# A change to a kernel

A Trainium2 kernel in raw Bass. Each change is traced through the code before it is run; then its result is given, and at the end why.

## The inputs

From the reference program:

~~~python
kernel_name = 'mk_audio_tower_d1_tok_audfeat768_r4_3a4d3a'
~~~

The reference program's inputs, by name, type and shape:

~~~text
x: float32 [8, 750, 192]
L0_tok_w_dw: float32 [192, 1, 7]
L0_tok_b_dw: float32 [192]
L0_tok_w_pw: float32 [192, 192, 1]
L0_tok_b_pw: float32 [192]
L0_tok_gamma: float32 [192]
L0_tok_beta: float32 [192]
L0_attn_w_qkv: float32 [192, 768]
L0_attn_temp: float32 [12, 1]
L0_attn_w_out: float32 [768, 192]
L0_attn_b_out: float32 [192]
L0_ffn_g1: float32 [192]
L0_ffn_b1: float32 [192]
L0_ffn_g2: float32 [192]
L0_ffn_b2: float32 [192]
L0_ffn_Wr: float32 [192]
L0_ffn_br: float32 []
L0_ffn_Wq: float32 [192, 192]
L0_ffn_bq: float32 [192]
L0_ffn_Wk: float32 [192, 192]
L0_ffn_bk: float32 [192]
L0_ffn_Wv: float32 [192, 192]
L0_ffn_bv: float32 [192]
L0_ffn_Wo: float32 [192, 192]
L0_ffn_bo: float32 [192]
L0_ffn_Wm: float32 [192, 192]
L0_ffn_bm: float32 [192]
L0_ffn_W1: float32 [192, 768]
L0_ffn_bf1: float32 [768]
L0_ffn_W2: float32 [768, 192]
L0_ffn_bf2: float32 [192]
~~~

## The kernel

This version passes the check below. Parts that the changes do not touch are left out, as marked.

~~~python
import concourse.bass as bass
from concourse import mybir
from contextlib import ExitStack
B, S, D, K = 8, 750, 192, 7
N = S // 2
P, T = 125, 3
C, CT = 96, 2
H1, IT = 12, 6
KF = N // 2 + 1
KL = D // 2 + 1
DV = D + 2
NE = N + 1
SEL = int(round(0.15 * N))
Q = 64
# ... lines 15 to 17 left out
        self.sem, self.per_batch = sem, per_batch
    def of(self, b, j=None):
        return self.sem, b * self.per_batch + (self.per_batch if j is None else j)
    def before(self, b, j=None):
        j = self.per_batch if j is None else j
        return self.sem, b * self.per_batch + (j - self.per_batch)
def audio_tower(nc, dram, out):
    fp32, bf16, fp32r = mybir.dt.float32, mybir.dt.bfloat16, mybir.dt.float32r
    ALU, ACT, AX = mybir.AluOpType, mybir.ActivationFunctionType, mybir.AxisListType
    with ExitStack() as ctx:
        def sb(name, shape, dt=fp32):
            return ctx.enter_context(nc.sbuf_tensor(name, shape, dt))
        def signal(name, per_batch=1):
            return Signal(ctx.enter_context(nc.semaphore(name)), per_batch)
# ... lines 32 to 36 left out
        ident = sb("ident_sb", [128, 128])
        rows = sb("rows_sb", [P, 8, D])
# ... lines 39 to 42 left out
        head_sel = sb("head_sel_sb", [128, IT, 128], fp32r)
# ... lines 44 to 54 stand in the diff
        fold = sb("fold_sb", [128, Q])
        later = sb("later_sb", [P, P])
        slot = sb("slot_sb", [Q, 1])
        w_1 = sb("w_1_sb", [128, 4, IT * 128], fp32r)
        b_1 = sb("b_1_sb", [128, IT])
# ... lines 60 to 66 stand in the diff
        n2T = sb("n2T", [128, 3, NE], fp32r)
# ... lines 68 to 79 left out
        ln1, ln2, ln3, ln5 = (norm_buffers(n) for n in (1, 2, 3, 5))
# ... lines 81 to 91 left out
        junk = sb("junk", [128, 2, NE])
        dots = sb("dots", [128, IT])
        natt = sb("natt", [128, IT])
# ... lines 95 to 113 stand in the diff
        psum_p = sb("psum_p", [128, IT])
        rsum_p = sb("rsum_p", [128, IT])
        probs = sb("probs", [128, IT, NE])
        head_sel32 = probs[:, :, 0:128]
        w_k32 = kT[:].rearrange("c t n -> c (t n)")[:, 0:CT * D].rearrange("c (t d) -> c t d", d=D)
        w_v32 = v[0:C + 1].rearrange("c t n -> c (t n)")[:, 0:CT * (D + 1)].rearrange("c (t d) -> c t d", d=D + 1)
        probsT = sb("probsT", [P, IT, T, 128])
        spreader = sb("spreader", [128, IT, 32])
# ... lines 122 to 130 stand in the diff
        w_1_32 = w_qkv32
# ... lines 132 to 134 left out
        yb = ctx.enter_context(nc.psum_tensor("yb", [128, 2, 512], fp32))
        zb = ctx.enter_context(nc.psum_tensor("zb", [128, 4, 512], fp32))
# ... lines 137 to 145 left out
        consts = signal("consts")
        pads, highs, lows = signal("pads"), signal("highs"), signal("lows")
# ... lines 148 to 163 left out
        hb_done, h1_done = signal("hb_done"), signal("h1_done", 2)
# ... lines 165 to 180 stand in the diff
        ql_ready, qmax_done, prob_done = signal("ql_ready", CT), signal("qmax_done", IT), signal("prob_done", IT)
# ... lines 182 to 184 left out
        ao_ready, att_done = signal("ao_ready"), signal("att_done")
        mix_ready, h2_done = signal("mix_ready", 2), signal("h2_done", 2)
# ... lines 187 to 193 left out
        def tok(t):
            return slice(P * t, P * (t + 1))
        def chan(c):
            return slice(C * c, C * (c + 1))
        def pieces(dst, name, cols=slice(None)):
            dst = dst if isinstance(dst, bass.AP) else dst[:]
            n = dst.shape[0]
            cut = n - n % 16
            src = dram[name]
            return [(dst[r0:r1, cols], src[r0:r1, cols]) for r0, r1 in ((0, cut), (cut, n)) if r1 > r0]
        firsts = pieces(w_pw, "w_pw") + pieces(dw[C:C + 1, 0, :], "ones_row")
        dfts = pieces(dft_n, "dft_n") + pieces(dft_d, "dft_d")
        norms = pieces(ident, "ident") + pieces(rows, "rows", slice(0, 2))
        qkvs = pieces(w_qkv32, "w_qkv")
# ... lines 208 to 216 stand in the diff
        def split_parts(k):
# ... lines 218 to 225 stand in the diff
            step(2, 1, 0, 3)
            with eng.Fori(3, B - 1) as i:
                step(i, i - 1, i - 2, i + 1)
# ... lines 229 to 234 stand in the diff
            return (zb[:, 0], zb[:, 1], yb[:, 0], yb[:, 1], zb[:, 0], zb[:, 1])[j]
        def first(b):
            return isinstance(b, int) and b == 0
# ... lines 238 to 240 left out
        def _(sp):
            sp.dma_start(w_dw[:], dram["w_dw"]).then_inc(taps_in.sem, 16)
            sp.dma_start(x_in[:], dram["x"][0]).then_inc(x_ready.sem, 16)
            for dst, src in firsts:
                sp.dma_start(dst, src).then_inc(first_in.sem, 16)
            for dst, src in dfts:
                sp.dma_start(dst, src).then_inc(dft_in.sem, 16)
            for dst, src in norms:
                sp.dma_start(dst, src).then_inc(norm_in.sem, 16)
# ... lines 250 to 279 left out
            for k, (t0, t1) in enumerate(((0, 2), (2, 3))):
                sp.wait_ge(*y_done.of(B - 1, k + 1))
                sp.dma_start(out[B - 1].rearrange("(t p) d -> p t d", p=P)[:, t0:t1], y_out[:, t0:t1, :]).then_inc(stored.sem, 16)
            sp.wait_ge(stored.sem, 16 * B + 16)
        @block.vector
# ... lines 285 to 291 stand in the diff
                for t in range(T):
                    ins = dve.bn_stats(buffers[0][:, t, :], src[:, t, :])
# ... lines 294 to 301 left out
            def plus_eps(buffers, ve):
                dve.tensor_scalar(buffers[2][:], buffers[1][:, :, 1], EPS, None, ALU.add).then_inc(ve.sem, 1)
            def depthwise(b, k0, k1):
# ... lines 305 to 310 left out
                for k in range(k0, k1):
                    for c in range(CT):
                        src = x_in[:, c, k:k + S]
# ... lines 314 to 320 left out
            def depthwise_first():
                dve.wait_ge(*x_ready.of(0))
                for t in range(T):
# ... lines 324 to 326 left out
                    for k in range(K):
                        for c in range(CT):
                            src, dst = x_in[:, c, k + f0:k + f1], dw[0:C, c, f0:f1]
# ... lines 330 to 336 left out
            def split_low(k):
                weight, high, low = split_parts(k)
                dve.wait_ge(highs.sem, 1 if k == 0 else WEIGHTS)
                dve.tensor_tensor(low, weight, high, ALU.subtract).then_inc(lows.sem, 1)
            def pool_pairs(b):
                if not first(b):
                    dve.wait_ge(*fa_ready.before(b))
                for t in range(T):
                    dve.wait_ge(*relu_done.of(b, t + 1))
                    src = frames(t)
# ... lines 347 to 388 left out
            def front_input(b):
                for c in range(CT):
                    dve.wait_ge(*xhT_high.of(b, c + 1))
                    stacked_low(c, xhT, xb).then_inc(xhT_done.sem, 1)
# ... lines 393 to 433 left out
            def scaled_weights(b):
# ... lines 435 to 441 left out
                dve.reciprocal(natt[:], natt[:]).then_inc(att_steps.sem, 1)
# ... lines 443 to 445 left out
            def third_norm(b):
                dve.wait_ge(*hb_done.of(b))
                for k, (t0, t1) in enumerate(((0, 2), (2, 3))):
                    dve.wait_ge(*o_ready.of(b, k + 1))
                    dve.tensor_tensor(res[:, t0:t1, :], xb[0:P, k, 0:D * (t1 - t0)].rearrange("p (t d) -> p t d", d=D),
                                      res[:, t0:t1, :], ALU.add).then_inc(h1_done.sem, 1)
# ... lines 452 to 454 left out
                var = ln3[1][:, :, 1]
                dve.tensor_scalar(ve34[:, 0, :], var, EPS, None, ALU.add)
                dve.tensor_scalar(ve34[:, 1, :], var, 1 + EPS, EPS * EPS, ALU.mult, ALU.add).then_inc(ve3.sem, 1)
# ... lines 458 to 470 stand in the diff
                    dve.wait_ge(*h2_done.before(b))
# ... lines 472 to 527 stand in the diff
                    dve.wait_ge(*ql_ready.before(b))
                for c in range(CT):
                    ins = dve.tensor_tensor(qb[:, c, :, :], zb[0:C, 3, Q * c:Q * c + Q].unsqueeze(1).to_broadcast([C, 2, Q]),
                                            q_mask[:].unsqueeze(2).to_broadcast([C, 2, Q]), ALU.mult)
                ins.then_inc(qb_done.sem, 1)
            def attention_max(b, j):
# ... lines 534 to 536 left out
                dve.tensor_reduce(nmax[:, j:j + 1], score_bank(j)[:, 0:N], AX.X, ALU.max, negate=True).then_inc(qmax_done.sem, 1)
            def attention_sum(b):
                dve.wait_ge(*prob_done.of(b))
                dve.reciprocal(rsum_p[:], psum_p[:]).then_inc(rsum_done.sem, 1)
# ... lines 541 to 543 left out
                dve.tensor_tensor(spreader[:], rsum_p[:].unsqueeze(2).to_broadcast([128, IT, 32]),
                                  pair[:].unsqueeze(1).to_broadcast([128, IT, 32]), ALU.mult).then_inc(spreader_done.sem, 1)
            def attention_context(b):
                dve.wait_ge(*cx0_done.of(b))
                odd = zb[0:C, 0, 0:4 * Q].rearrange("c (k a q) -> c k a q", k=CT, a=2)[:, :, 1, :]
                dve.scalar_tensor_tensor(out=cx1[:], in0=odd, scalar=parity[:, 1:2], in1=cx0[:],
                                         op0=ALU.mult, op1=ALU.add).then_inc(cx1_done.sem, 1)
# ... lines 551 to 556 left out
            def attention_out(b):
                dve.wait_ge(*ao_ready.of(b))
# ... lines 559 to 569 stand in the diff
                                      zed[:, t0:t1, :], ALU.add).then_inc(h2_done.sem, 1)
                dve.wait_ge(*h2_done.of(b))
                stats(h2, ln5, bn5)
# ... lines 573 to 576 left out
                for t in range(T):
                    dve.scalar_tensor_tensor(out=n2[:, t, :], in0=h2[:, t, :], scalar=ln5[1][:, t, 0:1], in1=rows[:, 5, :],
                                             op0=ALU.subtract, op1=ALU.mult).then_inc(n2t_done.sem, 1)
            def fifth_norm_end(b):
                dve.wait_ge(*rs5.of(b))
                for t in range(T):
                    dve.wait_ge(*n2t_done.of(b, t + 1))
                    dve.scalar_tensor_tensor(out=n2[:, t, :], in0=n2[:, t, :], scalar=ln5[3][:, t:t + 1], in1=rows[:, 6, :],
                                             op0=ALU.mult, op1=ALU.add).then_inc(n2_done.sem, 1)
# ... lines 586 to 589 left out
            def result(b, i):
                if i == 0:
                    dve.wait_ge(*h12_done.of(b))
                t0, t1 = ((0, 2), (2, 3))[i]
                dve.wait_ge(*w2_ready.of(b, i + 1))
                src = yb[0:P, i, 0:D * (t1 - t0)].rearrange("p (t d) -> p t d", d=D) if not ends(b) else zb[0:P, t0:t1, 0:D]
                dve.tensor_tensor(y_out[:, t0:t1, :], src,
                                  res_f[:, t0:t1, :], ALU.add).then_inc(y_done.sem, 1)
            def step(p, q, r, w):
                front, middle, last = p is not None, q is not None, r is not None
# ... lines 600 to 607 left out
# ... lines 608 to 627 stand in the diff
                    queries(q)
                if front:
                    front_input(p)
# ... lines 631 to 636 stand in the diff
# ... lines 637 to 640 left out
                if front:
                    token_norms(p)
                    if first(p):
                        dve.tensor_copy(head_sel[:], head_sel32).then_inc(consts.sem, 1)
# ... lines 645 to 680 left out
        def _(pool):
            pool.memset(half3[:], -0.5).then_inc(consts.sem, 1)
# ... lines 683 to 689 stand in the diff
            pool.memset(nT[C:C + 1, 1, 0, 0:N].bitcast(fp32), 0.0).then_inc(pads.sem, 1)
            pool.wait_ge(pads.sem, PADS)
            def power(b, out_, in_, ve, rs):
                pool.wait_ge(*ve.of(b))
                pool.tensor_tensor(out_[:], in_[:], half3[:] if len(in_.shape) == 3 else half3[:, 0, :], ALU.pow).then_inc(rs.sem, 1)
            def residual(b):
# ... lines 696 to 699 left out
                pool.tensor_tensor(res_f[:], res_q[:], h2[:], ALU.add).then_inc(h12_done.sem, 1)
# ... lines 701 to 729 left out
        def _(act):
            def relu(b):
                if not first(b):
                    act.wait_ge(*xhT_ready.before(b))
                for t in range(T):
                    act.wait_ge(*pw_ready.of(b, t + 1))
                    src = frames(t)
                    act.activation(even[:, t, :], src[:, 0:D], ACT.Relu).then_inc(relu_done.sem, 1)
            def split_high(k):
                weight, high, _ = split_parts(k)
# ... lines 740 to 751 left out
            def front_input(b):
                act.wait_ge(*xhT_ready.of(b))
                if first(b):
                    act.wait_ge(pads.sem, PADS)
                else:
                    act.wait_ge(*qkv_ready.before(b))
                for c in range(CT):
                    act.activation(xhT[64 * c:128, c, 0:N], xb[64 * c:128, c, 0:N], ACT.Copy).then_inc(xhT_high.sem, 1)
                if first(b):
                    act.wait_ge(consts.sem, FILLS)
# ... lines 762 to 768 left out
            def token_exp(b):
                act.wait_ge(*lmax_done.of(b))
                act.activation(lg[:, 0:N], xb[:, 0, 0:N], ACT.Exp, bias=lgm[:, 0:1], accum_out=lgm[:, 1:2]).then_inc(lexp_done.sem, 1)
# ... lines 772 to 778 left out
            def routed_input(b):
                act.wait_ge(*nT_ready.of(b))
                if not first(b):
                    act.wait_ge(*mix_ready.before(b))
                else:
                    act.wait_ge(pads.sem, PADS)
# ... lines 785 to 827 stand in the diff
                    act.wait_ge(pads.sem, PADS)
# ... lines 829 to 834 left out
            def turned(b, j):
                act.wait_ge(*prT_ready.of(b, j + 1))
                act.activation(probsT[:, j, :, :], zb[0:P, 2 + j % 2, 0:T * 128].rearrange("p (t q) -> p t q", q=128),
                               ACT.Copy).then_inc(prT_done.sem, 1)
# ... lines 839 to 857 left out
            def step(p, q, r, w):
                front, middle, last = p is not None, q is not None, r is not None
# ... lines 860 to 874 left out
                if first(p):
# ... lines 876 to 878 left out
# ... lines 879 to 885 stand in the diff
# ... lines 886 to 888 left out
# ... lines 889 to 903 stand in the diff
# ... lines 904 to 924 left out
        def _(pe):
            mm = pe.matmul
# ... lines 927 to 933 stand in the diff
                    for t in range(T):
                        ins = pe.transpose(dst[0:128, c, tok(t)], src[:, t, 64 * c:64 * c + 128], ident[0:P, 0:P])
                return ins
            pe.wait_ge(first_in.sem, FIRST)
            def split_product(o, a, b, start, stop):
                for k, l in ((0, 0), (0, 1), (1, 0)):
                    ins = mm(o, a[:, k], b[:, l], start=start and k + l == 0, stop=stop and k == 1)
                return ins
            def stacked_product(o, w, j, x, rest=None):
                cols = slice(128 * j, 128 * j + 128)
# ... lines 944 to 984 left out
            def front_input(b):
                if first(b):
                    pe.wait_ge(norm_in.sem, NORM)
                pe.wait_ge(*xh_done.of(b))
                stacked_transposes(xh, xb).then_inc(xhT_ready.sem, 1)
# ... lines 990 to 1023 left out
            def routed_input(b):
# ... lines 1025 to 1027 left out
                transposes(nr, zb).then_inc(nT_ready.sem, 1)
            def keys_values(b, p):
                if first(b):
                    pe.wait_ge(pads.sem, PADS)
# ... lines 1032 to 1036 left out
                    pe.wait_ge(*h2_done.before(b))
# ... lines 1038 to 1103 stand in the diff
                    pe.wait_ge(*gelu_done.of(r, IT - 1 + c))
                for i in range(3):
                    rows32 = slice(32 * i, 32 * i + 32)
                    ins = mm(score_bank(3 * c + i)[:, 0:N], qb[rows32, c, :, :].rearrange("p h q -> p (h q)"), kT[rows32, c, 0:N],
                             start=True, stop=True)
                ins.then_inc(ql_ready.sem, 1)
# ... lines 1110 to 1115 stand in the diff
                for t in range(T):
                    ins = pe.transpose(zb[0:P, 2 + j % 2, 128 * t:128 * t + 128], probs[:, j, tok(t)], ident[:])
# ... lines 1118 to 1127 left out
            def context(b):
                pe.wait_ge(*spreader_done.of(b))
                for c in range(CT):
                    ins = mm(zb[0:C, 1, 4 * Q + Q * c:5 * Q + Q * c], spreader[:, 3 * c:3 * c + 3, :].rearrange("p j d -> p (j d)"),
                             fold[:], start=True, stop=True)
# ... lines 1133 to 1149 stand in the diff
                pe.wait_ge(*n2_done.of(b))
                stacked_transposes(n2, zb).then_inc(n2T_ready.sem, 1)
            def forward_up(b, j):
                if j == 0:
                    pe.wait_ge(*n2T_done.of(b))
                    if first(b):
                        pe.wait_ge(lows.sem, WEIGHTS)
                        pe.wait_ge(*prob_done.of(b))
                    else:
                        pe.wait_ge(*y_done.before(b))
                if j >= 2:
                    pe.wait_ge(*gelu_done.of(b, j - 1))
                ins = stacked_product(yb[:, j % 2, 0:NE], w_1, j, n2T)
                ins.then_inc(w1_ready.sem, 1)
# ... lines 1164 to 1181 left out
            def step(p, q, r, w):
                front, middle, last = p is not None, q is not None, r is not None
# ... lines 1184 to 1196 left out
                if last:
                    forward_up(r, 1)
                if middle:
# ... lines 1200 to 1227 stand in the diff
                    if middle:
# ... lines 1229 to 1252 left out
                if front:
                    spread(p, 2)
# ... lines 1255 to 1265 stand in the diff
                if last and front:
# ... lines 1267 to 1276 stand in the diff
                if front:
# ... lines 1278 to 1288 left out
def kernel(**inputs):
# ... lines 1290 to 1298 left out
    def with_row(w, row):
        extra = np.stack([row, np.zeros_like(row)])[None]
        return np.concatenate([tiles(w, C), extra], 0)
# ... lines 1302 to 1313 left out
    data = {
# ... lines 1315 to 1328 left out
        "w_out": tiles(a["L0_attn_w_out"], 128),
        "w_k": tiles(a["L0_ffn_Wk"], C),
        "b_k": a["L0_ffn_bk"].reshape(CT, C).T,
        "w_v": with_row(np.concatenate([a["L0_ffn_Wv"], a["L0_ffn_Wr"][:, None]], 1),
                        np.concatenate([a["L0_ffn_bv"], a["L0_ffn_br"].reshape(1)])),
# ... lines 1334 to 1339 stand in the diff
        "fold": (p128[:, None] % 64 == q).astype(f),
        "later": np.triu(np.ones((P, P), f), 1),
        "slot": np.where(q < SEL, q, -1).astype(f)[:, None],
# ... lines 1343 to 1349 stand in the diff
    for name, value in data.items():
        value = np.ascontiguousarray(value)
        assert value.dtype == f, name
        arrays[f"in_{name}"] = value
        dram[name] = nc.dram_tensor(f"in_{name}", value.shape, mybir.dt.float32, kind="ExternalInput").ap()
# ... lines 1355 to 1358 left out
~~~

## The check

Each version is built for the chip and then run in the instruction-level simulator with its race detector on. The run must end, and the outputs must be finite and agree with the reference within bounds. A version can fail by a data race, a semaphore race, a deadlock, NaN or inf, wrong values, a read of memory that it has not written, or a refusal by the build. The simulator fills memory that was never written with NaN and refuses most reads of bytes that still belong to an earlier tile.

## Change 1, to the kernel above

~~~diff
--- before.py
+++ after.py
@@ -44,11 +44,10 @@
         w_out = sb("w_out_sb", [128, IT, D])
         w_k = sb("w_k_sb", [C, 2, CT, D], fp32r)
         b_k = sb("b_k_sb", [C, CT])
-        w_v = sb("w_v_sb", [C + 1, 2, CT, DV], fp32r)
+        w_vm = sb("w_vm_sb", [C + 1, 2, CT, DV + D], fp32r)
         w_q = sb("w_q_sb", [C + 1, CT, D])
         w_o = sb("w_o_sb", [C + 1, CT, D])
-        w_m = sb("w_m_sb", [C + 1, CT, D])
-        w_mp = sb("w_mp", [C + 1, 2, CT, D], fp32r)
+        w_m = sb("w_m_sb", [C + 1, CT, D + 1])
         q_mask = sb("q_mask_sb", [C, 2])
         parity = sb("parity_sb", [C, 2])
         pair = sb("pair_sb", [128, 32])
@@ -60,7 +59,7 @@
         w_2 = sb("w_2_sb", [128, IT, D])
         half3 = sb("half3", [P, 2, T])
         ones = sb("ones", [P, C])
-        ones_bf = sb("ones_bf", [P, Q], bf16)
+        ones_bf = sb("ones_bf", [P, Q + 1], bf16)
         res = sb("res", [P, T, D])
         res_q = sb("res_q", [P, T, D])
         zed = sb("zed", [P, T, D])
@@ -95,19 +94,17 @@
         w_oa = scratch[:].rearrange("p a n -> p (a n)")[:, 0:IT * D].rearrange("p (j d) -> p j d", d=D)
         ve34 = sb("ve34", [P, 2, T])
         rs34 = sb("rs34", [P, 2, T])
-        nr = sb("nr", [P, T, D + 2])
+        nr = sb("nr", [P, T, CT, C + 1])
         nT = sb("nT", [C + 1, 2, CT, NE], fp32r)
         kT = sb("kT", [C, CT, NE])
         v = sb("v", [P, T, D])
         sexp = sb("sexp", [P, T])
         less = sb("less", [P, T, NE], bf16)
-        putT = sb("putT", [Q, NE])
-        put = sb("put", [P, T, Q])
-        pl_s = sb("pl_s", [1, 1])
-        pl_r = sb("pl_r", [1, 1])
-        pl_row = sb("pl_row", [1, D])
-        pl = sb("pl", [C, CT])
-        nsT = sb("nsT", [C + 1, CT, Q])
+        putT = sb("putT", [Q + 1, NE])
+        score_row = sb("score_row", [Q + 1, NE])
+        put = sb("put", [P, T, Q + 1])
+        pl = sb("pl", [Q + 1, 2])
+        nsT = sb("nsT", [C + 1, CT, Q + 1])
         msel = sb("msel", [Q, D])
         qb = sb("qb", [C, CT, 2, Q])
         nmax = sb("nmax", [128, IT])
@@ -122,9 +119,10 @@
         cx0 = sb("cx0", [C, CT, Q])
         cx1 = sb("cx1", [C, CT, Q])
         cxT = sb("cxT", [C + 1, CT, Q])
-        att = sb("att", [Q, D])
+        att = sb("att", [Q + 1, D])
         n2 = sb("n2", [P, T, D])
         h2 = sb("h2", [P, T, D])
+        w_m32 = h2[0:C + 1].rearrange("c t n -> c (t n)")[:, 0:CT * D].rearrange("c (t d) -> c t d", d=D)
         table_hint = sb("table_hint", [1, 1])
         gelu = sb("gelu", [128, IT, NE])
         w_qkv32 = gelu[:].rearrange("c j n -> c (j n)")[:, 0:2 * IT * 128].rearrange("c (t i) -> c t i", t=2)
@@ -165,16 +163,15 @@
         bn3, ag3, ve3, rs3 = signal("bn3"), signal("ag3"), signal("ve3"), signal("rs3")
         z_done, nrt_done, nr_done = signal("z_done", T), signal("nrt_done", T), signal("nr_done", T)
         nT_ready, nT_high, nT_done = signal("nT_ready"), signal("nT_high"), signal("nT_done")
-        sc_row_high, sc_row_done = signal("sc_row_high"), signal("sc_row_done")
-        pwm_high, pwm_low = signal("pwm_high"), signal("pwm_low")
-        k_ready, kT_done = signal("k_ready"), signal("kT_done")
+        sc_copied, sc_row_done = signal("sc_copied"), signal("sc_row_done")
+        zm_done, bias_done = signal("zm_done", 2), signal("bias_done")
+        k_ready, kT_done = signal("k_ready", CT), signal("kT_done", CT)
         v_ready, v_done, sexp_done = signal("v_ready", 2), signal("v_done", 2), signal("sexp_done", 2)
-        sc_steps = signal("sc_steps", 2)
+        sc_steps = signal("sc_steps", 3)
         sb_ready, less_done, eq_done = signal("sb_ready"), signal("less_done", T), signal("eq_done", T)
         rk_ready, putT_done = signal("rk_ready"), signal("putT_done")
         put_ready, put_done = signal("put_ready"), signal("put_done")
-        pl_ready, pl_steps, pwm_ready, pwm_done = signal("pl_ready"), signal("pl_steps", 3), signal("pwm_ready"), signal("pwm_done")
-        pl_turned, pl_done = signal("pl_turned"), signal("pl_done")
+        pl_steps = signal("pl_steps", 3)
         ns_ready, ns_done = signal("ns_ready"), signal("ns_done")
         q_ready, qb_done = signal("q_ready"), signal("qb_done")
         ms_ready, ms_done = signal("ms_ready"), signal("ms_done")
@@ -208,9 +205,9 @@
         heads = (pieces(head_mask, "head_mask") + pieces(temp, "temp") + pieces(head_sel32, "head_sel") + pieces(low_rows, "low_rows")
                  + pieces(rows, "rows", slice(2, 8)))
         rests = [x for dst, name in (
-            (w_out, "w_out"), (w_k32, "w_k"), (w_v32, "w_v"), (w_m, "w_m"), (w_2, "w_2"), (w_q, "w_q"), (w_o, "w_o"),
+            (w_out, "w_out"), (w_k32, "w_k"), (w_v32, "w_v"), (w_m32, "w_m"), (w_m, "w_ms"), (w_2, "w_2"), (w_q, "w_q"), (w_o, "w_o"),
             (b_k, "b_k"), (q_mask, "q_mask"), (parity, "parity"), (pair, "pair"), (fold, "fold"), (later, "later"), (slot, "slot"), (b_1, "b_1"),
-            (nsT[C:C + 1, 0, :], "ones_q"), (cxT[C:C + 1, 0, :], "ones_q2")) for x in pieces(dst, name)]
+            (cxT[C:C + 1, 0, :], "ones_q2")) for x in pieces(dst, name)]
         PADS, WEIGHTS = 6, 5
         FILLS, SELECTORS = 5, 6
         FIRST, DFT, NORM, QKV, HEAD, REST = (16 * len(x) for x in (firsts, dfts, norms, qkvs, heads, rests))
@@ -218,8 +215,8 @@
             if k < 2:
                 parts = (w_qkv, w_1)[k]
                 return w_qkv32, parts[:, 0:2, :], parts[:, 2:4, :]
-            weight, parts = ((w_k32, w_k), (w_v32, w_v), (w_m[:], w_mp))[k - 2]
-            return weight, parts[:, 0, :, 0:weight.shape[-1]], parts[:, 1, :, 0:weight.shape[-1]]
+            weight, parts = ((w_k32, w_k[:]), (w_v32, w_vm[:, :, :, 0:D + 1]), (w_m32, w_vm[:, :, :, DV:DV + D]))[k - 2]
+            return weight, parts[:, 0], parts[:, 1]
         def pipeline(eng, step):
             step(0, None, None, 1)
             step(1, 0, None, 2)
@@ -229,6 +226,8 @@
             step(B - 1, B - 2, B - 3, None)
             step(None, B - 1, B - 2, None)
             step(None, None, B - 1, None)
+        def halves(rows192):
+            return rows192.rearrange("p (c x) -> p c x", x=C)
         def frames(t):
             return xb[0:P, t] if t < 2 else zb[0:P, 3]
         def score_bank(j):
@@ -285,7 +284,7 @@
         def _(dve):
             dve.memset(ones[:], 1.0).then_inc(consts.sem, 1)
             dve.memset(ones_bf[:], 1.0).then_inc(consts.sem, 1)
-            dve.memset(nr[:, :, D + 1:D + 2], 1.0).then_inc(consts.sem, 1)
+            dve.memset(nr[:, :, 0, C:C + 1], 1.0).then_inc(consts.sem, 1)
             dve.memset(w_s[:, :, N:NE], 1.0).then_inc(consts.sem, 1)
             dve.wait_ge(taps_in.sem, 16)
             def stats(src, buffers, bn):
@@ -458,13 +457,13 @@
                 if not first(b):
                     dve.wait_ge(*ns_ready.before(b))
                 for t in range(T):
-                    dve.scalar_tensor_tensor(out=nr[:, t, 0:D], in0=res[:, t, :], scalar=ln3[1][:, t, 0:1], in1=rows[:, 3, :],
+                    dve.scalar_tensor_tensor(out=nr[:, t, :, 0:C], in0=halves(res[:, t, :]), scalar=ln3[1][:, t, 0:1], in1=halves(rows[:, 3, :]),
                                              op0=ALU.subtract, op1=ALU.mult).then_inc(nrt_done.sem, 1)
             def third_norm_end(b):
                 dve.wait_ge(*rs3.of(b))
                 for t in range(T):
                     dve.wait_ge(*nrt_done.of(b, t + 1))
-                    dve.scalar_tensor_tensor(out=nr[:, t, 0:D], in0=nr[:, t, 0:D], scalar=rs34[:, 1, t:t + 1], in1=rows[:, 4, :],
+                    dve.scalar_tensor_tensor(out=nr[:, t, :, 0:C], in0=nr[:, t, :, 0:C], scalar=rs34[:, 1, t:t + 1], in1=halves(rows[:, 4, :]),
                                              op0=ALU.mult, op1=ALU.add).then_inc(nr_done.sem, 1)
             def block_input(b):
                 if not first(b):
@@ -472,56 +471,53 @@
                 for t in range(T):
                     dve.tensor_scalar(zed[:, t, :], res[:, t, :], ln3[1][:, t, 0:1], rs34[:, 0, t:t + 1],
                                       ALU.subtract, ALU.mult).then_inc(z_done.sem, 1)
-            def pooled_row(b):
-                dve.wait_ge(*pwm_high.of(b))
-                dve.tensor_tensor(w_mp[C:C + 1, 1, 1, :], w_m[C:C + 1, 1, :], w_mp[C:C + 1, 0, 1, :], ALU.subtract)\
-                   .then_inc(pwm_low.sem, 1)
             def routed_input(b):
                 dve.wait_ge(*nT_high.of(b))
                 dve.tensor_tensor(nT[0:C, 1, :, 0:N], zb[0:C, 0:2, 0:N], nT[0:C, 0, :, 0:N], ALU.subtract).then_inc(nT_done.sem, 1)
-            def score_row(b):
-                dve.wait_ge(*sc_row_high.of(b))
-                dve.tensor_tensor(nT[C:C + 1, 1, 1, 0:N], zb[C:C + 1, 2, 0:N], nT[C:C + 1, 0, 1, 0:N], ALU.subtract)\
-                   .then_inc(sc_row_done.sem, 1)
             def scores(b):
                 dve.wait_ge(*sexp_done.of(b))
                 dve.tensor_scalar(sexp[:], sexp[:], 1.0, None, ALU.add).then_inc(sc_steps.sem, 1)
                 dve.wait_ge(*sc_steps.of(b, 1))
-                dve.reciprocal(nr[:, :, D], sexp[:]).then_inc(sc_steps.sem, 1)
+                dve.reciprocal(nr[:, :, 1, C], sexp[:]).then_inc(sc_steps.sem, 1)
+                dve.reciprocal(put[:, :, Q], sexp[:]).then_inc(sc_steps.sem, 1)
+            def block_mix(b):
+                dve.wait_ge(*z_done.of(b))
+                for k, (t0, t1) in enumerate(((0, 2), (2, 3))):
+                    dve.wait_ge(*v_ready.of(b, k + 1))
+                    dve.tensor_tensor(zed[:, t0:t1, :], zb[0:P, t0:t1, DV:DV + D], zed[:, t0:t1, :], ALU.add).then_inc(zm_done.sem, 1)
             def ranks(b):
                 dve.wait_ge(*sb_ready.of(b))
                 if not first(b):
                     dve.wait_ge(*rk_ready.before(b))
                 for t in range(T):
-                    dve.scalar_tensor_tensor(out=less[:, t, tok(t)], in0=zb[0:P, 2, tok(t)], scalar=nr[:, t, D:D + 1], in1=later[:],
+                    dve.scalar_tensor_tensor(out=less[:, t, tok(t)], in0=zb[0:P, 3, tok(t)], scalar=nr[:, t, 1, C:C + 1], in1=later[:],
                                              op0=ALU.is_equal, op1=ALU.mult).then_inc(eq_done.sem, 1)
                 for t in range(T):
                     if t > 0:
-                        dve.tensor_scalar(less[:, t, 0:P * t], zb[0:P, 2, 0:P * t], nr[:, t, D:D + 1], None, ALU.is_gt)
+                        dve.tensor_scalar(less[:, t, 0:P * t], zb[0:P, 3, 0:P * t], nr[:, t, 1, C:C + 1], None, ALU.is_gt)
                     if t < T - 1:
-                        dve.tensor_scalar(less[:, t, P * t + P:N], zb[0:P, 2, P * t + P:N], nr[:, t, D:D + 1], None, ALU.is_ge)
+                        dve.tensor_scalar(less[:, t, P * t + P:N], zb[0:P, 3, P * t + P:N], nr[:, t, 1, C:C + 1], None, ALU.is_ge)
                     dve.wait_ge(*eq_done.of(b, t + 1))
-                    dve.scalar_tensor_tensor(out=less[:, t, tok(t)], in0=zb[0:P, 2, tok(t)], scalar=nr[:, t, D:D + 1],
+                    dve.scalar_tensor_tensor(out=less[:, t, tok(t)], in0=zb[0:P, 3, tok(t)], scalar=nr[:, t, 1, C:C + 1],
                                              in1=less[:, t, tok(t)], op0=ALU.is_gt, op1=ALU.add).then_inc(less_done.sem, 1)
-            def pooled_tokens(b):
-                dve.wait_ge(*pl_ready.of(b))
-                dve.tensor_scalar(pl_s[:], zb[0:1, 1, D + 1:D + 2], 1e-6, None, ALU.add).then_inc(pl_steps.sem, 1)
-                dve.wait_ge(*pl_steps.of(b, 1))
-                dve.reciprocal(pl_r[:], pl_s[:]).then_inc(pl_steps.sem, 1)
-                dve.wait_ge(*pl_steps.of(b, 2))
-                if not first(b):
-                    dve.wait_ge(*pl_turned.before(b))
-                dve.tensor_scalar(pl_row[:], zb[0:1, 1, 0:D], pl_r[:], None, ALU.mult).then_inc(pl_steps.sem, 1)
-            def pooled_columns(b):
-                dve.wait_ge(*pl_turned.of(b))
-                if not first(b):
-                    dve.wait_ge(*pwm_ready.before(b))
-                dve.tensor_copy(pl[:], zb[0:C, 1, 2 * D:2 * D + CT]).then_inc(pl_done.sem, 1)
             def slots(b):
                 dve.wait_ge(*rk_ready.of(b))
                 if not first(b):
                     dve.wait_ge(*mix_ready.before(b))
-                dve.tensor_scalar(putT[:, 0:N], zb[0:Q, 3, 0:N], slot[:], None, ALU.is_equal).then_inc(putT_done.sem, 1)
+                dve.tensor_scalar(putT[0:Q, 0:N], zb[0:Q, 2, 0:N], slot[:], None, ALU.is_equal).then_inc(putT_done.sem, 1)
+            def unselected_scores(b):
+                dve.wait_ge(*sc_copied.of(b))
+                dve.scalar_tensor_tensor(out=putT[Q:Q + 1, 0:N], in0=zb[Q:Q + 1, 2, 0:N], scalar=SEL - 0.5, in1=score_row[Q:Q + 1, 0:N],
+                                         op0=ALU.is_gt, op1=ALU.mult).then_inc(sc_row_done.sem, 1)
+            def pooled_row(b):
+                dve.wait_ge(*ms_ready.of(b))
+                dve.tensor_scalar(pl[Q:Q + 1, 0:1], zb[Q:Q + 1, 3, 256 + D:256 + D + 1], 1e-6, None, ALU.add).then_inc(pl_steps.sem, 1)
+                dve.wait_ge(*pl_steps.of(b, 1))
+                dve.reciprocal(pl[Q:Q + 1, 1:2], pl[Q:Q + 1, 0:1]).then_inc(pl_steps.sem, 1)
+                dve.wait_ge(*pl_steps.of(b, 2))
+                if not first(b):
+                    dve.wait_ge(*mix_ready.before(b))
+                dve.tensor_scalar(att[Q:Q + 1, :], zb[Q:Q + 1, 3, 256:256 + D], pl[Q:Q + 1, 1:2], None, ALU.mult).then_inc(pl_steps.sem, 1)
             def queries(b):
                 dve.wait_ge(*q_ready.of(b))
                 if not first(b):
@@ -559,11 +555,11 @@
                 dve.wait_ge(*ms_done.of(b))
                 if not first(b):
                     dve.wait_ge(*mix_ready.before(b))
-                dve.tensor_tensor(att[:], zb[0:Q, 1, 0:D], msel[:], ALU.subtract).then_inc(att_done.sem, 1)
+                dve.tensor_tensor(att[0:Q, :], zb[0:Q, 1, 0:D], msel[:], ALU.subtract).then_inc(att_done.sem, 1)
             def fifth_norm(b):
                 if not first(b):
                     dve.wait_ge(*h12_done.before(b))
-                dve.wait_ge(*z_done.of(b))
+                dve.wait_ge(*zm_done.of(b))
                 for k, (t0, t1) in enumerate(((0, 2), (2, 3))):
                     dve.wait_ge(*mix_ready.of(b, k + 1))
                     dve.tensor_tensor(h2[:, t0:t1, :], zb[0:P, 2 + k, 0:D * (t1 - t0)].rearrange("p (t d) -> p t d", d=D),
@@ -608,20 +604,17 @@
                 depthwise(w, *taps[0])
                 if middle:
                     scores(q)
+                    block_mix(q)
                     ranks(q)
                 if front:
                     spectrum_stats(p)
                 if middle:
                     slots(q)
-                    pooled_tokens(q)
                 if front:
                     spectrum_center(p)
-                if middle:
-                    pooled_columns(q)
-                if front:
                     spectrum_norm(p)
                 if middle:
-                    score_row(q)
+                    unselected_scores(q)
                 if front:
                     second_norm(p)
                 if middle:
@@ -631,6 +624,7 @@
                 if first(p):
                     for k in range(1, WEIGHTS):
                         split_low(k)
+                    dve.tensor_tensor(w_o[C:C + 1, 0, :], w_o[C:C + 1, 0, :], w_m32[C:C + 1, 0, :], ALU.subtract).then_inc(bias_done.sem, 1)
                 if middle:
                     pooled_row(q)
                 for j in range(IT):
@@ -683,7 +677,7 @@
             for tokens in (xhT, n2T):
                 pool.memset(tokens[:, :, N:NE].bitcast(fp32), 0.0).then_inc(pads.sem, 1)
             pool.memset(nT[:, :, :, N:NE].bitcast(fp32), 0.0).then_inc(pads.sem, 1)
-            pool.memset(w_v[:, :, :, D + 1:DV].bitcast(fp32), 0.0).then_inc(pads.sem, 1)
+            pool.memset(w_vm[:, :, :, D + 1:DV].bitcast(fp32), 0.0).then_inc(pads.sem, 1)
             pool.wait_ge(pads.sem, 4)
             pool.memset(nT[C:C + 1, 0, 0, 0:N].bitcast(fp32), 1.0).then_inc(pads.sem, 1)
             pool.wait_ge(pads.sem, 5)
@@ -785,43 +779,35 @@
                     act.wait_ge(lows.sem, WEIGHTS)
                 act.activation(nT[0:C, 0, :, 0:N], zb[0:C, 0:2, 0:N], ACT.Copy).then_inc(nT_high.sem, 1)
             def keys_values(b):
-                act.wait_ge(*k_ready.of(b))
                 if not first(b):
                     act.wait_ge(*ql_ready.before(b))
                 for c in range(CT):
-                    ins = act.activation(kT[:, c, 0:N], zb[0:C, 2 + c, 0:N], ACT.Identity, bias=b_k[:, c:c + 1])
-                ins.then_inc(kT_done.sem, 1)
+                    act.wait_ge(*k_ready.of(b, c + 1))
+                    act.activation(kT[:, c, 0:N], zb[0:C, 2 + c, 0:N], ACT.Identity, bias=b_k[:, c:c + 1]).then_inc(kT_done.sem, 1)
                 for k, (t0, t1) in enumerate(((0, 2), (2, 3))):
-                    src = zb[0:P, k, 0:DV * (t1 - t0)].rearrange("p (t d) -> p t d", d=DV)
                     act.wait_ge(*v_ready.of(b, k + 1))
                     if k == 0 and not first(b):
                         act.wait_ge(*pv_ready.before(b))
-                    act.activation(sexp[:, t0:t1], src[:, :, D], ACT.Exp, scale=-1.0).then_inc(sexp_done.sem, 1)
+                    act.activation(sexp[:, t0:t1], zb[0:P, t0:t1, D], ACT.Exp, scale=-1.0).then_inc(sexp_done.sem, 1)
                 for k, (t0, t1) in enumerate(((0, 2), (2, 3))):
-                    src = zb[0:P, k, 0:DV * (t1 - t0)].rearrange("p (t d) -> p t d", d=DV)
-                    act.activation(v[:, t0:t1, :], src[:, :, 0:D], ACT.Copy).then_inc(v_done.sem, 1)
-            def score_row(b):
-                act.wait_ge(*less_done.of(b))
-                act.activation(nT[C:C + 1, 0, 1, 0:N], zb[C:C + 1, 2, 0:N], ACT.Copy).then_inc(sc_row_high.sem, 1)
-            def pooled_row(b):
-                act.wait_ge(*pwm_ready.of(b))
-                if not first(b):
-                    act.wait_ge(*pwm_low.before(b))
-                act.activation(w_m[C:C + 1, 1, :], zb[0:1, 1, 64:64 + D], ACT.Copy).then_inc(pwm_done.sem, 1)
-                act.wait_ge(*pwm_done.of(b))
-                act.activation(w_mp[C:C + 1, 0, 1, :], w_m[C:C + 1, 1, :], ACT.Copy).then_inc(pwm_high.sem, 1)
+                    act.activation(v[:, t0:t1, :], zb[0:P, t0:t1, 0:D], ACT.Copy).then_inc(v_done.sem, 1)
+            def copy_scores(b):
+                act.wait_ge(*sb_ready.of(b))
+                if not first(b):
+                    act.wait_ge(*sc_row_done.before(b))
+                act.activation(score_row[Q:Q + 1, 0:N], zb[Q:Q + 1, 3, 0:N], ACT.Copy).then_inc(sc_copied.sem, 1)
             def slots(b):
                 act.wait_ge(*put_ready.of(b))
-                act.activation(put[:], zb[0:P, 0, 0:T * Q].rearrange("p (t q) -> p t q", q=Q), ACT.Copy).then_inc(put_done.sem, 1)
+                act.activation(put[:, :, 0:Q], zb[0:P, 0, 0:T * Q].rearrange("p (t q) -> p t q", q=Q), ACT.Copy).then_inc(put_done.sem, 1)
             def selected(b):
                 act.wait_ge(*ns_ready.of(b))
-                act.activation(nsT[0:C, 0, :], zb[0:C, 3, 0:Q], ACT.Copy)
-                act.activation(nsT[:, 1, :], zb[0:C + 1, 3, Q:2 * Q], ACT.Copy).then_inc(ns_done.sem, 1)
+                act.activation(nsT[:, 0, :], zb[0:C + 1, 3, 0:Q + 1], ACT.Copy)
+                act.activation(nsT[0:C, 1, :], zb[0:C, 3, Q + 1:2 * Q + 2], ACT.Copy).then_inc(ns_done.sem, 1)
             def selected_mix(b):
                 act.wait_ge(*ms_ready.of(b))
                 if not first(b):
                     act.wait_ge(*att_done.before(b))
-                act.activation(msel[:], zb[0:Q, 1, 0:D], ACT.Copy).then_inc(ms_done.sem, 1)
+                act.activation(msel[:], zb[0:Q, 3, 256:256 + D], ACT.Copy).then_inc(ms_done.sem, 1)
             def exponentials(b, j):
                 act.wait_ge(*qmax_done.of(b, j + 1))
                 if j == 0 and first(b):
@@ -879,7 +865,7 @@
                     act.wait_ge(w_1_in.sem, 16)
                     split_high(1)
                 if middle:
-                    score_row(q)
+                    copy_scores(q)
                 if last:
                     gelus(r, 0)
                     gelus(r, 1)
@@ -889,15 +875,14 @@
                 if last:
                     gelus(r, 3)
                 if middle:
-                    pooled_row(q)
                     selected(q)
                 if last:
                     gelus(r, 4)
                     gelus(r, 5)
+                if front:
+                    front_input(p)
                 if middle:
                     selected_mix(q)
-                if front:
-                    front_input(p)
                 if last and middle:
                     act.activation(table_hint[:], ones[0:1, 0:1], ACT.Exp)
                 for j in range(IT):
@@ -927,7 +912,7 @@
             def transposes(src, dst):
                 for c in range(CT):
                     for t in range(T):
-                        ins = pe.transpose(dst[0:C, c, tok(t)], src[:, t, chan(c)], ident[0:P, 0:P])
+                        ins = pe.transpose(dst[0:C, c, tok(t)], src[:, t, c, 0:C], ident[0:P, 0:P])
                 return ins
             def stacked_transposes(src, dst):
                 for c in range(CT):
@@ -1038,66 +1023,55 @@
                 for k in range(CT):
                     for c in range(CT):
                         ins = split_product(zb[0:C, 2 + k, 0:NE], w_k[:, :, c, chan(k)], nT[0:C, :, c, :], c == 0, c == 1)
-                ins.then_inc(k_ready.sem, 1)
-                for t in range(T):
-                    o = zb[0:P, t // 2, DV * (t % 2):DV * (t % 2) + DV]
-                    split_product(o, nT[:, :, 0, tok(t)], w_v[:, :, 0, :], True, False)
-                    ins = split_product(o, nT[0:C, :, 1, tok(t)], w_v[0:C, :, 1, :], False, True)
+                    ins.then_inc(k_ready.sem, 1)
+                for t in range(T):
+                    if t == 2:
+                        pe.wait_ge(*kT_done.of(b, 1))
+                    o = zb[0:P, t, 0:DV + D]
+                    split_product(o, nT[:, :, 0, tok(t)], w_vm[:, :, 0, :], True, False)
+                    ins = split_product(o, nT[0:C, :, 1, tok(t)], w_vm[0:C, :, 1, :], False, True)
                     if t:
                         ins.then_inc(v_ready.sem, 1)
             def score_sums(b):
                 pe.wait_ge(*kT_done.of(b))
-                pe.wait_ge(*sc_steps.of(b))
-                for t in range(T):
-                    ins = pe.transpose(zb[0:P, 2, tok(t)], nr[:, t, D:D + 1].to_broadcast([P, P]), ident[0:P, 0:P])
+                pe.wait_ge(*sc_steps.of(b, 2))
+                for t in range(T):
+                    ins = pe.transpose(zb[0:P, 3, tok(t)], nr[:, t, 1, C:C + 1].to_broadcast([P, P]), ident[0:P, 0:P])
                 ins.then_inc(sb_ready.sem, 1)
-            def pooled_sums(b):
+            def ranks(b):
                 pe.wait_ge(*v_done.of(b))
-                for t in range(T):
-                    ins = mm(zb[0:1, 1, 0:D + 2], nr[:, t, D:D + 1], nr[:, t, :], start=(t == 0), stop=(t == T - 1))
-                ins.then_inc(pl_ready.sem, 1)
-            def pooled_columns(b):
-                pe.wait_ge(*pl_steps.of(b))
-                for c in range(CT):
-                    ins = mm(zb[0:C, 1, 2 * D + c:2 * D + c + 1], pl_row[:, chan(c)], ones[0:1, 0:1], start=True, stop=True)
-                ins.then_inc(pl_turned.sem, 1)
-            def pooled_row(b):
-                pe.wait_ge(*pl_done.of(b))
-                for c in range(CT):
-                    ins = mm(zb[0:1, 1, 64:64 + D], pl[:, c:c + 1], w_m[0:C, c, :], start=(c == 0), stop=(c == 1))
-                ins.then_inc(pwm_ready.sem, 1)
-            def ranks(b):
+                pe.wait_ge(*zm_done.of(b))
                 pe.wait_ge(*less_done.of(b))
                 for t in range(T):
-                    ins = mm(zb[0:Q, 3, 0:N], ones_bf[:], less[:, t, 0:N], start=(t == 0), stop=(t == T - 1))
+                    ins = mm(zb[0:Q + 1, 2, 0:N], ones_bf[:], less[:, t, 0:N], start=(t == 0), stop=(t == T - 1))
                 ins.then_inc(rk_ready.sem, 1)
             def slots(b):
                 pe.wait_ge(*putT_done.of(b))
                 for t in range(T):
-                    ins = mm(zb[0:P, 0, Q * t:Q * t + Q], putT[:, tok(t)], ident[0:Q, 0:Q], start=True, stop=True)
+                    ins = mm(zb[0:P, 0, Q * t:Q * t + Q], putT[0:Q, tok(t)], ident[0:Q, 0:Q], start=True, stop=True)
                 ins.then_inc(put_ready.sem, 1)
             def selected(b):
+                pe.wait_ge(*sc_copied.of(b))
+                pe.wait_ge(*sc_steps.of(b))
                 pe.wait_ge(*put_done.of(b))
                 for c in range(CT):
-                    cols = chan(0) if c == 0 else slice(C, D + 1)
+                    n = C + 1 - c
                     for t in range(T):
-                        ins = mm(zb[0:C + c, 3, Q * c:Q * c + Q], nr[:, t, cols], put[:, t, :], start=(t == 0), stop=(t == T - 1))
+                        ins = mm(zb[0:n, 3, (Q + 1) * c:(Q + 1) * c + Q + 1], nr[:, t, c, 0:n], put[:, t, :], start=(t == 0), stop=(t == T - 1))
                 ins.then_inc(ns_ready.sem, 1)
-            def selected_products(b):
+            def selected_queries(b):
                 pe.wait_ge(*ns_done.of(b))
                 for k in range(CT):
                     o = zb[0:C, 3, Q * k:Q * k + Q]
-                    mm(o, w_q[:, 0, chan(k)], nsT[:, 0, :], start=True, stop=False)
-                    ins = mm(o, w_q[0:C, 1, chan(k)], nsT[0:C, 1, :], start=False, stop=True)
+                    mm(o, w_q[:, 0, chan(k)], nsT[:, 0, 0:Q], start=True, stop=False)
+                    ins = mm(o, w_q[0:C, 1, chan(k)], nsT[0:C, 1, 0:Q], start=False, stop=True)
                 ins.then_inc(q_ready.sem, 1)
-                pe.wait_ge(*pwm_done.of(b))
-                for c in range(CT):
-                    ins = mm(zb[0:Q, 1, 0:D], nsT[:, c, :], w_m[:, c, :], start=(c == 0), stop=(c == 1))
-                ins.then_inc(ms_ready.sem, 1)
+            def selected_mix(b):
+                mm(zb[0:Q + 1, 3, 256:256 + D + 1], nsT[:, 0, :], w_m[:, 0, :], start=True, stop=False)
+                mm(zb[0:Q + 1, 3, 256:256 + D + 1], nsT[0:C, 1, :], w_m[0:C, 1, :], start=False, stop=True).then_inc(ms_ready.sem, 1)
             def logits(b, c, r):
                 if c == 0:
                     pe.wait_ge(*qb_done.of(b))
-                    pe.wait_ge(*ms_done.of(b))
                 else:
                     pe.wait_ge(*prob_done.of(b, 2))
                 if r is not None:
@@ -1110,6 +1084,9 @@
             def turn(b, j):
                 if j == 0:
                     pe.wait_ge(*sc_row_done.of(b))
+                if j == 1:
+                    pe.wait_ge(*ms_done.of(b))
+                    pe.wait_ge(*pl_steps.of(b))
                 if j >= 2:
                     pe.wait_ge(*prT_done.of(b, j - 1))
                 pe.wait_ge(*prob_done.of(b, j + 1))
@@ -1133,17 +1110,14 @@
                 ins.then_inc(rsT_ready.sem, 1)
             def attention_out(b):
                 pe.wait_ge(*cxT_done.of(b))
+                if first(b):
+                    pe.wait_ge(bias_done.sem, 1)
                 mm(zb[0:Q, 1, 0:D], cxT[:, 0, :], w_o[:, 0, :], start=True, stop=False)
                 mm(zb[0:Q, 1, 0:D], cxT[0:C, 1, :], w_o[0:C, 1, :], start=False, stop=True).then_inc(ao_ready.sem, 1)
-            def mixed(b, t):
-                if t == 0:
-                    pe.wait_ge(*pwm_low.of(b))
-                for c in range(CT):
-                    split_product(zb[0:P, 2 + t // 2, D * (t % 2):D * (t % 2) + D], nT[:, :, c, tok(t)], w_mp[:, :, c, :], c == 0, False)
             def replaced(b, t):
                 if t == 0:
                     pe.wait_ge(*att_done.of(b))
-                ins = mm(zb[0:P, 2 + t // 2, D * (t % 2):D * (t % 2) + D], putT[:, tok(t)], att[:], start=False, stop=True)
+                ins = mm(zb[0:P, 2 + t // 2, D * (t % 2):D * (t % 2) + D], putT[:, tok(t)], att[:], start=True, stop=True)
                 if t:
                     ins.then_inc(mix_ready.sem, 1)
             def forward_input(b):
@@ -1200,28 +1174,27 @@
                     score_sums(q)
                 if front:
                     over_channels(p)
-                if middle:
-                    pooled_sums(q)
+                if last:
+                    forward_up(r, 2)
+                if middle:
                     ranks(q)
                 if last:
-                    forward_up(r, 2)
                     forward_up(r, 3)
                 if middle:
                     slots(q)
-                    pooled_columns(q)
                 if last:
                     forward_up(r, 4)
                 if middle:
-                    pooled_row(q)
                     selected(q)
                 if last:
                     forward_up(r, 5)
                 if middle:
-                    selected_products(q)
+                    selected_queries(q)
                 if front:
                     front_input(p)
                 if middle:
                     logits(q, 0, r)
+                    selected_mix(q)
                 for j in range(IT):
                     if front:
                         qkv(p, j)
@@ -1255,11 +1228,9 @@
                     spread(p, 3)
                 if middle:
                     context(q)
-                    mixed(q, 0)
                 if front:
                     spread(p, 4)
                 if middle:
-                    mixed(q, 2)
                     attention_out(q)
                 if front:
                     spread(p, 5)
@@ -1267,10 +1238,8 @@
                     forward_down(r, 2, 0)
                     forward_down(r, 2, 1)
                 if middle:
-                    replaced(q, 0)
-                    mixed(q, 1)
-                    replaced(q, 1)
-                    replaced(q, 2)
+                    for t in range(T):
+                        replaced(q, t)
                 if last and front:
                     for j in range(2, IT):
                         forward_down(r, 2, j)
@@ -1334,6 +1303,7 @@
         "w_q": with_row(a["L0_ffn_Wq"], a["L0_ffn_bq"]),
         "w_o": with_row(a["L0_ffn_Wo"], a["L0_ffn_bo"]),
         "w_m": with_row(a["L0_ffn_Wm"], a["L0_ffn_bm"]),
+        "w_ms": with_row(np.concatenate([a["L0_ffn_Wm"], np.zeros((D, 1), f)], 1), np.eye(1, D + 1, D, dtype=f)[0]),
         "q_mask": 0.25 * (np.arange(C)[:, None] // 16 % 2 == np.arange(2)).astype(f),
         "parity": (np.arange(C)[:, None] // 16 % 2 == np.arange(2)).astype(f),
         "pair": (p128[:, None] // 64 == np.arange(32) // 16).astype(f),
@@ -1343,7 +1313,7 @@
         "w_1": stacked(a["L0_ffn_W1"]),
         "b_1": a["L0_ffn_bf1"].reshape(IT, 128).T,
         "w_2": tiles(a["L0_ffn_W2"], 128),
-        "ones_q": np.ones((1, Q), f), "ones_q2": np.ones((1, Q), f),
+        "ones_q2": np.ones((1, Q), f),
     }
     nc = bacc.Bacc("TRN2", target_bir_lowering=False, num_devices=1, dynamic_dma_scratch_size=4096)
     arrays, dram = {}, {}
~~~

### Trace

1. The hunks, in order.
- Buffers: `w_v`, `w_mp` merge into `w_vm` [97,2,2,386]; `w_m` gains a column; `ones_bf` 65 wide; `nr` [125,3,2,97]; `putT`, `put`, `nsT`, `att` gain index 64; new `score_row`, `pl`; `w_m32` aliases `h2`.
- Signals: new `sc_copied`, `zm_done` (2), `bias_done`; `k_ready`, `kT_done` count 2; `sc_steps` 3.
- `rests`, `split_parts`, `halves`, the `nr` memset.
- DVE: `scores`, `block_mix` (reads zb banks 0..2), `ranks` (bank 3), `slots` and `unselected_scores` (bank 2), `pooled_row` (bank 3), `fifth_norm`, step order, `w_o` bias row.
- Pool memset on `w_vm`.
- ACT: `keys_values`, `copy_scores`, `slots`, `selected`, `selected_mix`, step order.
- PE: `keys_values` writes banks 0..3, `score_sums` bank 3, `ranks` bank 2, `selected` and `selected_mix` bank 3, new waits in `turn` and `attention_out`, `mixed` removed, `replaced` starts its group.
- Host: `w_ms` added, `ones_q` dropped.

2. Shapes and first writes. DV + D = 194 + 192 = 386 fp32, within one 512-column bank. `w_vm` columns 0:193 come from split 3, column 193 from the pool memset, 194:386 from split 4, so all are written. `REST` is computed from `len(rests)`; `PADS` stays 6 with the same six memsets, and the DVE still makes four `consts` increments. `w_ms` has 193 columns and 97 rows, as `w_m`. `nr[:, t, 0, 96]` is memset and `nr[:, t, 1, 96]` is written by `scores`. `nsT[96, 0, :]` now comes from `selected` with n = 97. `nT[C, :, 1]` is no longer written, and the remaining matmuls read only `nT[0:C, :, 1, ...]`. No unwritten read shows.

3. PE `keys_values`. `k_ready` is 2b+1 after bank 2 and 2b+2 after bank 3. Token tiles t = 0, 1, 2 go to banks 0, 1, 2. Does t = 2 overwrite bank 2 while ACT still reads keys from it? `pe.wait_ge(*kT_done.of(b, 1))` closes that. `v_ready` is 2b+1 after t = 1 and 2b+2 after t = 2.

4. Readers of banks 0..2 after `v_ready`. ACT runs, in order:
- Exp k=0 on `zb[0:P, 0:2, D]`, then `sexp_done` = 2b+1;
- Exp k=1 on `zb[0:P, 2:3, D]`, then `sexp_done` = 2b+2;
- Copy of `zb[0:P, 0:2, 0:D]` into `v`, `v_done` = 2b+1;
- Copy of `zb[0:P, 2:3, 0:D]`, `v_done` = 2b+2.

DVE runs `scores(q)`, which waits `sexp_done.of(b)` = 2b+2 and issues three small instructions on [125,3], and then `block_mix(q)`. That function waits `z_done.of(b)` and `v_ready.of(b, k + 1)` only, then reads `zb[0:P, t0:t1, DV:DV + D]`: banks 0 and 1 for k=0, bank 2 for k=1, partitions 0..124.

5. Does anything order `block_mix` against the two ACT copies? DVE knows that the Exps have finished, but the copies come after them on ACT. `v_done` is waited on only by PE `ranks`, and no DVE line before `block_mix` waits on it. The ACT copies wait on neither `zm_done` nor any DVE signal of this stage. For b = 0, ACT starts its 384-element copy from banks 0 and 1 as `sexp_done` reaches 2, while DVE reaches the same banks after three tiny instructions. The columns are disjoint (0:192 against 194:386) and both accesses are reads. The Trainium skill, "PSUM — Partial Sum Buffer", states that two different engines on one bank and quadrant collide, ScalarE read with VectorE read included, also on disjoint columns. The pair shares all four quadrants of banks 0, 1 and 2. This is an unordered bank conflict, present for every batch.

6. Bank 3 after `score_sums`. PE waits `kT_done.of(b)`, so the keys have left bank 3, and `sc_steps.of(b, 2)` = 3b+2 covers the reciprocal into `nr`. After `sb_ready`, DVE `ranks` reads `zb[0:P, 3, ...]`, waiting `sb_ready` and `rk_ready.before`. ACT `copy_scores` reads `zb[Q:Q + 1, 3, 0:N]`, partition 64, waiting `sb_ready.of(b)` and `sc_row_done.before(b)`. The removed `score_row` had `act.wait_ge(*less_done.of(b))`, which placed its read after all of `ranks`; that wait went with it. Both engines are now released by the same increment onto bank 3, quadrant 2. This is a second unordered pair of the same kind.

7. PE `ranks` writes bank 2 after `v_done`, `zm_done` and `less_done`, so both readers of step 4 are finished. PE `slots` writes bank 0 later, behind the same waits. DVE `slots` and `unselected_scores` read bank 2 on one engine; the latter follows `slots`, which waited `rk_ready`, and itself waits `sc_copied`. Its single SBUF input and output sit on partition 64. PE `turn(b, 0)` writes bank 2 after `sc_row_done.of(b)`, which closes that reuse.

8. PE `selected` writes bank 3 columns 0:65 and 65:130 after `sc_copied`, `sc_steps` = 3b+3 (for `put[:, :, Q]`) and `put_done`; `less_done` was waited earlier. The two groups run one after the other, and a start clears bits, not data. `selected_queries` waits `ns_done` before it overwrites the bank. `selected_mix` writes columns 256:449 after `logits(q, 0, r)` waited `qb_done`, so the DVE `queries` read is over. After `ms_ready`, ACT reads partitions 0..63 of bank 3 and DVE `pooled_row` reads partition 64: different quadrants, which the same PSUM page allows. `turn(b, 1)` waits `ms_done` and `pl_steps` before writing bank 3.

9. Removed waits. `logits` loses `ms_done`, which guarded bank 1, now unused by `selected_mix`. `replaced` loses `pwm_low`; it reads `att[64]` and `putT[64]`, covered by the `pl_steps` and `sc_row_done` waits in `turn`. `att[64]` is rewritten after `mix_ready.before(b)`. With `start=True`, t = 1 clears bits in bank 2 but leaves the finished t = 0 data.

10. `zed` in `block_mix` is read after `z_done.of(b)`, and `fifth_norm` waits `zm_done`. The position of `block_input` in the DVE step is left out. The bias subtraction follows `split_low(4)`, which read `w_m32` after `highs`; both SBUF inputs start on partition 96, and PE waits `bias_done`. `h2` is first written by `fifth_norm(0)` one step later; its `zm_done` wait trails DVE instructions issued after the splits.

11. Values. `zed` gains n·Wm + bm for every token. Selected tokens add att − msel, where `w_ms` carries no bm and `w_o` loses bm, so bm cancels. Unselected tokens add score times `att[64]`, the pooled row over the score sum, delivered by the unit column of `w_ms`. This matches the old sum.

12. Weighing. Counts, shapes and values hold. Two ScalarE and VectorE reads of one PSUM bank and quadrant have no ordering line: banks 0..2 (step 5), met first, in batch 0, and bank 3 (step 6). Neither involves a write, so the forecast depends on the check counting read against read as a conflict. The forecast is a data race by PSUM bank conflict between `block_mix` and the ACT copy into `v`.

Verdict before the run: it fails with a data race (chance of passing: 30 in 100).

### Result

The version failed with a data race.

~~~text
PsumBankConflict: PSUM bank conflict (core 0): DVE READ(zb) and the earlier Activation READ(zb) both use PSUM bank 4, partitions 0-31, and nothing orders them: the earlier instruction is Activation instruction #44 and engine DVE is only synchronized with Activation instructions through #43.
Prior Instruction I-1883 : ACT Activation out=[dt.float32@v_set:[[576, 125], [1, 384]]] in=[dt.float32@zb_set:[[2048, 125], [512, 2], [1, 192]], 0, 1, 0] func=ActivationFunctionType.Copy  update:S[v_done]++1
Current Instruction I-443 : DVE TensorTensor wait:S[v_ready]>=1 out=[dt.float32@zed_set:[[576, 125], [1, 384]]] in=[dt.float32@zb_set+194:[[2048, 125], [512, 2], [1, 192]], dt.float32@zed_set:[[576, 125], [1, 384]]] op=AluOpType.add  update:S[zm_done]++1
~~~

## Trying a fix

Step 5 found this fault: the DVE read at `zb_set+194` in `block_mix` and Activation #44, the copy into `v`, share bank 4; DVE is synchronized only through #43. Waiting on `v_done` supplies the order. Step 6's same slip on `zb` bank 3 needs `less_done` before `copy_scores` reads.

~~~diff
--- before.py
+++ after.py
@@ -484,5 +484,5 @@
                 dve.wait_ge(*z_done.of(b))
                 for k, (t0, t1) in enumerate(((0, 2), (2, 3))):
-                    dve.wait_ge(*v_ready.of(b, k + 1))
+                    dve.wait_ge(*v_done.of(b, k + 1))
                     dve.tensor_tensor(zed[:, t0:t1, :], zb[0:P, t0:t1, DV:DV + D], zed[:, t0:t1, :], ALU.add).then_inc(zm_done.sem, 1)
             def ranks(b):
@@ -793,5 +793,5 @@
                     act.activation(v[:, t0:t1, :], zb[0:P, t0:t1, 0:D], ACT.Copy).then_inc(v_done.sem, 1)
             def copy_scores(b):
-                act.wait_ge(*sb_ready.of(b))
+                act.wait_ge(*less_done.of(b))
                 if not first(b):
                     act.wait_ge(*sc_row_done.before(b))
~~~

Each `v_done` count follows the copy of the same banks, and that copy already waited for `v_ready`, so both orders reach DVE. The last `less_done` follows every bank 3 read in `ranks`. Neither ACT copy waits for the DVE work that now trails it, so no cycle shows. The main risk is a second fault in the reuse of bank 3 or in left-out lines, since the first run stopped in batch 0. Passing is more likely than not. Chance of passing: 73 in 100.

The patched version passed the check.

The pass confirms both waits together; no run tested the bank 3 wait alone, and the patched version was not run on a chip. The patch cures both pairs and gives up their unordered overlap. The forecast's "Neither ACT copy waits for the DVE work that now trails it" fits only the copy into `v`: `copy_scores` itself trails `ranks`. No cycle follows, because `ranks`, and all that it waits behind on DVE and PE, needs nothing that ACT raises in `copy_scores` or behind it in that step.

## Why change 1 failed

The Trainium skill, "PSUM — Partial Sum Buffer", gives the rule: two engines may not use one bank and quadrant unordered, even for reads. Before the change no `block_mix` existed, DVE's next printed read of bank 1 waited `pl_ready`, raised behind `v_done`, and `score_row` waited `less_done`. By that page, a chip raises the collision error when the read streams overlap, and colliding readers mostly get wrong data.

The trace in hindsight. The forecast was right. Step 5 decided it, naming the pair, the columns and batch 0. The result settles step 12's doubt: read against read counts as a conflict.

Step 1 calls `pl` new, but a buffer `pl` stood before as [C, CT]. Two statements in step 2 are false, neither affecting the outcome. "Four `consts` increments": DVE has five printed, the fifth on the `head_sel` copy. "`nT[C, :, 1]` is no longer written": the pool memset of `nT[:, :, :, N:NE]` still writes its column 375. Step 9's "`replaced` loses `pwm_low`" is false too: that wait stood in the removed `mixed`, and `replaced` keeps its only wait, `att_done`.

Step 5's "waited on only by PE `ranks`" holds for printed lines alone. Step 10's "one step later" rested on left-out lines. Step 6's pair was not reached by the failing run; the patched version orders it.

To carry over. When a change merges two matmul outputs into one PSUM bank, or drops a wait before a PSUM read, list every TensorE write and every ScalarE and VectorE access of that bank and quadrant. Check that of each pair on two engines one is ordered after the other's completion, by its own wait or through a chain of waits, even for reads of disjoint columns. A wait for the matmul that filled the bank does not order its two readers.
